# A change to a kernel

A Trainium2 kernel in raw Bass. Each change is traced through the code before it is run; then its result is given, and at the end why.

## The inputs

The reference program's inputs, by name, type and shape:

~~~text
L0_attn_x: float32 [2, 1024, 128]
L0_attn_W_attn: float32 [128, 384]
L0_attn_b_attn: float32 [384]
L0_attn_W_proj: float32 [128, 128]
L0_attn_b_proj: float32 [128]
L0_ffn_weight: float32 [128, 128]
L0_ffn_ln_gamma: float32 [128]
L0_ffn_ln_beta: float32 [128]
L1_attn_Wq: float32 [1024, 128]
L1_attn_Wk: float32 [256, 128]
L1_attn_Wv: float32 [256, 128]
L1_attn_Wo: float32 [128, 1024]
L1_ffn_W_lin: float32 [128, 128]
L1_ffn_b_lin: float32 [128]
L1_ffn_gate_w: float32 [8, 128]
L1_ffn_left: float32 [8, 128, 4]
L1_ffn_right: float32 [8, 4, 128]
~~~

## The kernel

This version passes the check below. Parts that the changes do not touch are left out, as marked.

~~~python
from contextlib import ExitStack
import concourse.bass as bass
from concourse import mybir
F32 = mybir.dt.float32
BF16 = mybir.dt.bfloat16
F32R = mybir.dt.float32r
ALU = mybir.AluOpType
ACT = mybir.ActivationFunctionType
AX = mybir.AxisListType
RED = bass.bass_isa.ReduceOp
P = 128
B, T, C = 2, 1024, 128
NT = B * T // P
TPB = T // P
SPAN = 512
NSPAN = B * T // SPAN
TPS = SPAN // P
H0, D0 = 16, 8
GH = 4
NG = H0 // GH
GROUPS = [(b, g) for b in range(B) for g in range(NG)]
VW = 16
ALIBI_ROWS = 4
PRODUCTS = [(0, 0), (0, 1), (0, 2), (1, 0), (1, 1), (2, 0)]
MAX_K = ALIBI_ROWS + len(PRODUCTS) * D0
EXP_K = MAX_K + 3
HALF = P // 2
PAIRS = GH // 2
STRIP = 32
H1, KV1, D1 = 16, 4, 64
HPG = H1 // KV1
# ... lines 32 to 34 left out
PROJ_OF = [range(0, 4), range(4, 8), range(8, PROJ), range(0)]
V_BY_ACT = 0
SIN_SLOTS, TURN_SLOTS = 3, 4
E1, R1, TOPK = 8, 4, 2
# ... lines 39 to 45 stand in the diff
    WCOLS[_name] = (_at, _at + _n)
    _at += _n
NW = _at
FRONT, MID = WCOLS["bv"][0], WCOLS["q1"][0]
CCOLS = {}
_at = 0
for _name, _n in [("cos", T), ("sin", T), ("decay", H1 * P), ("qdec", QT * P), ("kdec", H1),
                  ("blkdec", 2 * QT)]:
    CCOLS[_name] = (_at, _at + _n)
    _at += _n
NC_ = _at
UNITS = [(0, [(0, 0, 512)]), (0, [(1, 1, 384), (3, 3, 128)]), (0, [(2, 2, 256)]),
         (1, [(0, 4, 512)]), (1, [(1, 4, 512)]), (1, [(2, 4, 512)]), (1, [(3, 4, 512)]),
         (1, [(4, 4, 512)]), (1, [(5, 5, 384), (7, 7, 128)]), (1, [(6, 6, 256)])]
# ... lines 60 to 110 stand in the diff
        def sb(name, shape, dt=F32, c=ctx):
            return c.enter_context(nc.sbuf_tensor(name, shape, dt))
        def sem(name):
            return ctx.enter_context(nc.semaphore(name))
        PS = ctx.enter_context(nc.psum_tensor("PS", [P, 8, 512], F32))
        x_sb = sb("x_sb", [P, NT, C])
        w_sb = sb("w_sb", [P, NW])
        c_sb = sb("c_sb", [P, NC_])
        right_sb = sb("right_sb", [E1 * R1, C])
        W = {n: w_sb[:, a:b] for n, (a, b) in WCOLS.items()}
        K = {n: c_sb[:, a:b] for n, (a, b) in CCOLS.items()}
        xn = sb("xn", [P, NT, C])
        xnT = sb("xnT", [P, B * T])
# ... lines 124 to 127 left out
        rstd2 = sb("rstd2", [P, NT])
        l0 = ExitStack()
        xn2T = sb("xn2T", [P, B * T], c=l0)
        split = ExitStack()
        part_a = sb("part_a", [P, 2, 3, T], BF16, split)
# ... lines 133 to 137 left out
        mrow = sb("mrow", [3 * GH, 2, T], BF16, l0)
        y = xnT[:, T:2 * T].rearrange("p (a n c) -> p a n c", n=TPS, c=C)
        yT = xn[:, TPB:NT, :].rearrange("p (a n) c -> p a (n c)", a=2)
        wq_a, wq_b, wq_c = xn[:, 0, :], xn[:, 1, :], W["ffn0"]
        vaug = sb("vaug", [P, NT, H0, VW], F32, l0)
        q_op = sb("q_op", [P, OP_SLOTS, PAIRS, T], BF16, l0)
        k_op = sb("k_op", [P, OP_SLOTS, PAIRS, T], BF16, l0)
        ops = (q_op, k_op)
        prob = sb("prob", [P, P_SLOTS, GH, SPAN], F32, l0)
# ... lines 147 to 160 stand in the diff
        twT = xn[0:E1 * R1, TPB:NT, :].rearrange("p (s n) c -> p s (n c)", s=2)
        oT = sb("oT", [P, 2, QT, SPAN], F32, l1)
        fT = sb("fT", [P, SPAN], F32, l1)
        vdec = sb("vdec", [P, 2, KV1, HPG, D1], F32, l1)
# ... lines 165 to 184 left out
        kept, top, col = of_spare(NT, 2 * E1), of_spare(NT, 8), of_spare(3, NT)
# ... lines 186 to 188 left out
        s_front, s_mid = sem("s_front"), sem("s_mid")
        s_pick = sem("s_pick")
        s_masks = sem("s_masks")
        s_big = sem("s_big")
# ... lines 193 to 195 left out
        s_std = sem("s_std")
        s_xn = sem("s_xn")
        fillA, freeA = sem("fillA"), sem("freeA")
# ... lines 199 to 202 left out
        s_left = sem("s_left")
        s_unit, s_unit_used = sem("s_unit"), sem("s_unit_used")
        s_scr = [sem(f"s_scr{i}") for i in range(B)]
        s_scr_fixed = sem("s_scr_fixed")
        s_rstd2 = sem("s_rstd2")
# ... lines 208 to 210 left out
        s_gmax = sem("s_gmax")
        s_gall = sem("s_gall")
        s_ffn = sem("s_ffn")
        s_clip = sem("s_clip")
# ... lines 215 to 221 stand in the diff
        s_pv = sem("s_pv")
        s_acc = sem("s_acc")
        s_out = sem("s_out")
        s_glx = sem("s_glx"); s_ex = sem("s_ex"); s_tw = sem("s_tw")
# ... lines 226 to 232 left out
        s_sc, s_sm = sem("s_sc"), sem("s_sm")
        s_kv = sem("s_kv")
        s_state, s_faded = sem("s_state"), sem("s_faded")
        s_o, s_oT = sem("s_o"), sem("s_oT")
# ... lines 237 to 243 stand in the diff
        def all_used(engine, n):
            for parity in range(2):
                engine.wait_ge(s_used[parity], (n - parity + 1) // 2)
        def part_of(m, a):
            i, n = divmod(m, 2)
            b, half = divmod(i, 2)
# ... lines 250 to 300 left out
        OP_EACH = 16 * 4
        SCR_EACH = 16 * 2 * len(PRODUCTS)
        @block.sync
        def _(sp):
# ... lines 305 to 312 stand in the diff
            sp.dma_start(w_sb[:, FRONT:MID], w[:, FRONT:MID]).then_inc(s_mid, 16)
            for b in range(B):
                sp.dma_start(q_scr[b, :, 0:ALIBI_ROWS, :], alibi_q).then_inc(s_scr_fixed, 16)
                for r0, r1, k0 in ((0, ALIBI_ROWS, 0), (MAX_K, EXP_K, ALIBI_ROWS)):
                    rows = alibi_k[k0:k0 + r1 - r0].rearrange("(o r) t -> o r t", o=1)
                    sp.dma_start(k_scr[b, :, r0:r1, :], rows.broadcast_to([H0, r1 - r0, T])).then_inc(s_scr_fixed, 16)
            def store_parts(b):
                for a in range(3):
                    for n in range(2):
                        sp.wait_ge(s_part[a], NSPAN * b + n + 3)
                        for j, product in enumerate(PRODUCTS):
                            if product[n] == a:
                                at = ALIBI_ROWS + D0 * j
                                sp.dma_start((q_scr, k_scr)[n][b, :, at:at + D0, :], parts[b][:, n, a, :]).then_inc(s_scr[b], 16)
            def load_ops(n):
                b, g = GROUPS[n]
                slot = n % OP_SLOTS
                if n >= OP_SLOTS:
                    sp.wait_ge(s_st, GH * NU * (n - OP_SLOTS + 1))
                if n == 1:
                    sp.wait_ge(s_scr_fixed, 16 * 3 * B)
                if n == 1 or n == NG:
                    sp.wait_ge(s_scr[b], SCR_EACH)
                for odd in range(2):
# ... lines 337 to 362 stand in the diff
                    return
                for m in ms:
                    n = PROJ * i + m
                    sp.wait_ge(s_pj_free, PJ_at[("p", i, m)] + 1)
                    if n >= TURN_SLOTS:
                        wait_rotated(sp, n - TURN_SLOTS + 1)
                    for odd in range(2):
                        sp.dma_start(turned[odd:P:2, n % TURN_SLOTS, :], by_sin[1 - odd:P:2, n % SIN_SLOTS, :]).then_inc(s_turned[n % TURN_SLOTS], 16)
            def store_out(i):
                sp.wait_ge(s_pj_free, PJ_at[("back", i)] + 1)
                sp.dma_start(ot[:, TPS * i:TPS * i + TPS, :], x_sb[:, TPS * i:TPS * i + TPS, :]).then_inc(s_out, 16)
# ... lines 374 to 382 left out
        def _(pe):
            mm, tr = nc.tensor.matmul, nc.tensor.transpose
# ... lines 385 to 399 left out
            for i in FIRST:
                pe.wait_ge(s_xn, TPS * (i + 1))
# ... lines 402 to 412 left out
            def item(k):
                kind, n, u = ITEMS[k]
                if k >= 2:
                    used(pe, k - 2)
# ... lines 417 to 450 stand in the diff
                    o = PS[:, ring:ring + 2, :]
                    if kind == "yt":
                        pe.wait_ge(s_acc, 1 + 2 * NG)
                        for m in range(2):
# ... lines 455 to 472 left out
                    else:
                        if kind == "xn2T":
                            pe.wait_ge(s_xn2, TPB * (n + 1))
                        else:
                            pe.wait_ge(s_xn, NT + TPB * (n + 1))
                        for j in range(TPB):
# ... lines 479 to 494 stand in the diff
                        pe.wait_ge(s_exp, k - ST_BANKS + 1)
                at = 0
                for j, i0, nn in UNITS[u][1]:
                    for h in heads:
                        rows = rows_of(h, EXP_K)
# ... lines 500 to 504 left out
            def pv(s):
                n, u = divmod(s, NU)
                b, g = GROUPS[n]
                half, segs = UNITS[u]
                pe.wait_ge(s_exp, GH * (s + 1))
# ... lines 510 to 512 left out
                at = 0
                for j, i0, nn in segs:
                    c0 = P * i0 - SPAN * half
                    for h in range(GH):
                        last = mm(PS[STRIP * h:STRIP * h + VW, 7, c0:c0 + nn], vaug[:, TPB * b + j, g * GH + h, :],
                                  prob[:, s % P_SLOTS, h, at:at + nn], start=(j == 0),
# ... lines 519 to 555 stand in the diff
                for half in range(2):
                    if s < NSTEP:
                        scores(s, range(GH // 2 * half, GH // 2 * (half + 1)))
                    for k in (beside[:len(beside) // 2], beside[len(beside) // 2:])[half]:
# ... lines 560 to 562 left out
            pe.wait_ge(s_exp, GH * NSTEP)
            all_used(pe, len(ITEMS))
            pe.wait_ge(s_acc, 1 + 2 * len(GROUPS))
            pe.wait_ge(s_ffn, 1)
            pe.wait_ge(s_clip, B)
            def turn_heads(i, g):
                b, half = divmod(i, 2)
                ps = unit_d(("yt", i, g))
# ... lines 571 to 574 left out
            def outputs_turned(i):
                ps = unit_a(("yT", i))
# ... lines 577 to 580 left out
            def project(i):
                ps = unit_a(("proj", i))
# ... lines 583 to 585 left out
            def back(i):
                pe.wait_ge(freeA, A_at[("proj", i)] + 1)
                ps = unit_d(("back", i))
# ... lines 589 to 607 left out
            def chunk_vk(c):
# ... lines 609 to 611 left out
                ps = bank7(("vk", c))
# ... lines 613 to 617 left out
            def score_pair(c, pr):
# ... lines 619 to 623 left out
                tiles = slice(HPG * pr, HPG * pr + HPG)
                for n, (k_part, q_part) in enumerate(((k_hi, q_hi), (k_hi, q_lo), (k_lo, q_hi))):
                    for q in range(2):
                        rows = slice(D1 * q, D1 * q + D1)
# ... lines 628 to 631 left out
            def mix(c, pr):
                first = c % TPB == 0
# ... lines 634 to 649 left out
            def kv_sums(c):
# ... lines 651 to 656 left out
                for g in range(KV1):
                    pr, q = divmod(g, 2)
                    last = mm(PS[D1 * q:D1 * q + D1, 6, 256 * pr:256 * pr + 256],
                              vk[:, c % 2, KV1 * D1 + D1 * g:KV1 * D1 + D1 * g + D1],
                              vdec[:, c % 2, g, :, :].rearrange("p h e -> p (h e)"), start=True, stop=True,
                              skip_group_check=True)
# ... lines 663 to 693 left out
            def turn_weighted(i):
                ps = bank7(("twT", i))
# ... lines 696 to 740 left out
        def _(v):
            n_dve = [0]
            vec = nc.vector
            def link(ins):
                n_dve[0] += 1
                ins.then_inc(dve, 1)
                v.wait_ge(dve, n_dve[0])
            def note(ins):
                n_dve[0] += 1
                return ins.then_inc(dve, 1)
            def settle():
                v.wait_ge(dve, n_dve[0])
            def moments(b, eps, load=False):
                tiles = range(TPB * b, TPB * b + TPB)
# ... lines 755 to 775 left out
            def left(m):
                v.wait_ge(s_part[0], m + 1)
                vec.scalar_tensor_tensor(out=rest[:, m, :], in0=PS[:, FRONT_BANK[m], :], scalar=W["bk"] if m % 2 else small[:, 7:8],
                                         in1=part_of(m, 0), op0=ALU.add, op1=ALU.subtract).then_inc(s_left, 1)
            def third(m):
                v.wait_ge(s_part[1], m + 1)
                vec.tensor_tensor(part_of(m, 2), rest[:, m, :], part_of(m, 1), ALU.subtract).then_inc(s_part[2], 1)
            moments(0, 1e-5, load=True)
            v.wait_ge(s_front, 16)
            vec.tensor_scalar(W["attn"][:, 0:C], W["attn"][:, 0:C], float(D0) ** -0.5, None, ALU.mult).then_inc(s_wq, 1)
            vec.tensor_scalar(small[:, 7:8], W["bq"], float(D0) ** -0.5, None, ALU.mult).then_inc(s_wq, 1)
# ... lines 787 to 791 left out
                left(m)
                third(m - 1)
            third(NSPAN - 1)
            normalise(1, 1)
# ... lines 796 to 803 stand in the diff
                link(vec.tensor_reduce(small[:, 0:1], W["ffn0"], AX.X, ALU.add, apply_absolute_value=True))
                vec.tensor_reduce(small[:, 1:2], xn2T[:, :], AX.X, ALU.max, apply_absolute_value=True).then_inc(s_gmax, 1)
            def ternary():
                v.wait_ge(s_gall, 2)
# ... lines 808 to 817 left out
                vec.tensor_scalar(wq_c[:, :], wq_b[:, :], small[:, 6:7], None, ALU.mult).then_inc(s_ffn, 1)
            def quantise():
                top_q = 128.0 - 1e-5
                for h in range(B):
                    cs = slice(T * h, T * h + T)
                    link(vec.tensor_scalar(xn2T[:, cs], xn2T[:, cs], small[:, 5:6], top_q, ALU.mult, ALU.min))
                    vec.tensor_scalar(xn2T[:, cs], xn2T[:, cs], -top_q, None, ALU.max).then_inc(s_clip, 1)
            vec.memset(PS[:, 7, :], 0.0).then_inc(s_acc, 1)
            def item(k):
                kind, n, u = ITEMS[k]
                if kind in BY_ACT:
                    return
                v.wait_ge(s_item, k + 1)
# ... lines 831 to 850 stand in the diff
                        if m == 0:
                            note(ins)
                    ins.then_inc(done, 1)
# ... lines 854 to 860 stand in the diff
                    vec.tensor_copy(xnT[:, T * n:T * n + T], both.rearrange("p a c -> p (a c)")).then_inc(done, 1)
# ... lines 862 to 867 stand in the diff
                return vec.tensor_tensor(y[:, i % 2, :, GH * D0 * g:GH * D0 * (g + 1)].rearrange("p n (h d) -> p n h d", d=D0),
                                         ps[:, :, 0:D0].rearrange("p (n h) d -> p n h d", h=GH),
                                         rden[:, g % 2, :].rearrange("p (n h a) -> p n h a", h=GH, a=1)
                                         .broadcast_to([P, TPS, GH, D0]), ALU.mult)
            def add_to_x(i, ps):
                xs = x_sb[:, TPS * i:TPS * i + TPS, :]
# ... lines 874 to 885 stand in the diff
                if s == FFN_STEP:
                    largest()
                if s == FFN_STEP + 2:
                    ternary()
                    quantise()
            def after_attention():
                v.wait_ge(s_big, 48)
# ... lines 893 to 930 left out
            def rope(i, ms):
                if i == NSPAN:
                    return
                for m in ms:
# ... lines 935 to 943 left out
                    dst = kr[:, i % 2, m, :] if m < 2 else qr[:, i % 2, m - 2, :]
                    note(vec.tensor_tensor(dst, PS[:, k % 2, :], K["cos"][:, t], ALU.mult))
                    if n >= SIN_SLOTS:
                        q, slot = divmod(n - SIN_SLOTS, TURN_SLOTS)
# ... lines 948 to 956 left out
            def low_parts(c, pairs):
# ... lines 958 to 961 left out
                for pr in pairs:
# ... lines 963 to 965 left out
                    tiles = slice(HPG * pr, HPG * pr + HPG)
# ... lines 967 to 971 left out
            def advance(c):
# ... lines 973 to 978 left out
                for q in range(2):
                    rows = slice(D1 * q, D1 * q + D1)
                    new = PS[rows, 6, :].rearrange("p (k e) -> p k e", e=D1)
                    dst = state[rows, (c + 1) % 2, :, rows]
# ... lines 983 to 1024 left out
        def _(a):
            sca = nc.scalar
            def wait_a(name):
                k = A_at[name]
                a.wait_ge(fillA, k + 1)
                return PS[:, bank_a(k)[0], :]
# ... lines 1031 to 1034 left out
            bias = (small[:, 7:8], W["bk"])
# ... lines 1036 to 1044 left out
            for m in range(NSPAN):
                a.wait_ge(s_qk, m + 1)
                sca.activation(part_of(m, 0), PS[:, FRONT_BANK[m], :], ACT.Identity, bias=bias[m % 2]).then_inc(s_part[0], 1)
# ... lines 1048 to 1051 left out
            def item(k):
                kind, n, u = ITEMS[k]
                if kind not in BY_ACT:
                    return
                ring = 3 + 2 * (k % 2)
                a.wait_ge(s_item, k + 1)
                if kind == "prep":
                    pair, o = divmod(u, 2)
# ... lines 1060 to 1067 stand in the diff
            for k, (name, i) in enumerate(UB):
                a.wait_ge(s_unit, k + 1)
# ... lines 1070 to 1075 stand in the diff
                             ps.rearrange("p (n h d) -> p n h d", n=TPS, d=D0)).then_inc(s_unit_used, 1)
                else:
                    m = 2 * i + "qk".index(name)
                    a.wait_ge(s_part[2], NSPAN)
                    sca.activation(rest[:, m - NSPAN, :], ps, ACT.Identity, bias=bias[m % 2]).then_inc(s_unit_used, 1)
                    a.wait_ge(s_unit_used, k + 1)
                    sca.copy(part_of(m, 0), rest[:, m - NSPAN, :]).then_inc(s_part[0], 1)
# ... lines 1083 to 1088 left out
            def acc(s):
                n, u = divmod(s, NU)
                if u in (2, 9):
                    a.wait_ge(s_pv, s + 1)
                    half = UNITS[u][0]
# ... lines 1094 to 1096 left out
            for s in range(NSTEP + 1):
# ... lines 1098 to 1108 left out
                        item(k)
                if s:
                    acc(s - 1)
                if s == LN1_STEP:
# ... lines 1113 to 1119 stand in the diff
                    return
                i, ch = divmod(c, TPS)
                t = slice(P * ch, P * ch + P)
                for pr in pairs:
# ... lines 1124 to 1129 left out
                    tiles = slice(HPG * pr, HPG * pr + HPG)
                    sca.copy(q_hi[:, c % 2, tiles, :], qr[:, i % 2, tiles, t]).then_inc(s_hi, 1)
                    if pr == 0:
                        sca.copy(k_hi[:, c % 2, :, :], kr[:, i % 2, :, t]).then_inc(s_hi, 1)
# ... lines 1134 to 1168 left out
            for c in range(NCH):
# ... lines 1170 to 1190 left out
                if c == GATE_CHUNK:
                    a.wait_ge(s_glx, 1)
                    sca.activation(ex[:, :, :], ex[:, :, :], ACT.Exp).then_inc(s_ex, 1)
# ... lines 1194 to 1198 left out
        def _(g_):
            po = nc.gpsimd
            po.memset(vaug[:, :, :, :], 0.0).then_inc(s_vaug, 1)
            g_.wait_ge(s_vaug, 1)
            po.memset(vaug[:, :, :, D0:D0 + 1], 1.0).then_inc(s_vaug, 1)
            for m in range(NSPAN, 2 * NSPAN):
                left = rest[:, m - NSPAN, :]
                g_.wait_ge(s_part[0], m + 1)
                po.tensor_tensor(left, left, part_of(m, 0), ALU.subtract).then_inc(s_left, 1)
                g_.wait_ge(s_part[1], m + 1)
# ... lines 1209 to 1228 stand in the diff
                    g_.wait_ge(s_unit, UB_AT["xnT", SECOND[-1]] + 1)
                po.tensor_scalar(xn[:, j, :], xn[:, j, :], rstd2[:, j:j + 1], None, ALU.mult).then_inc(s_xn2, 1)
            def whole_sums():
                g_.wait_ge(s_gmax, 1)
# ... lines 1233 to 1240 stand in the diff
                        if at == 0:
                            g_.wait_ge(s_exp, GH * (s + 1))
                        blk = prob[:, s % P_SLOTS, :, at:at + P]
# ... lines 1244 to 1251 stand in the diff
                    whole_sums()
            g_.wait_ge(s_acc, 1 + 2 * len(GROUPS))
            g_.wait_ge(s_big, 48)
            po.memset(state[:, :, :, :], 0.0).then_inc(s_zero, 1)
            def rotate(i, ms):
                if i == NSPAN:
                    return
                for m in ms:
                    n = PROJ * i + m
                    g_.wait_ge(s_turned[n % TURN_SLOTS], 32 * (n // TURN_SLOTS + 1))
                    dst, done = (kr[:, i % 2, m, :], s_kr) if m < 2 else (qr[:, i % 2, m - 2, :], s_qr)
                    po.tensor_tensor(dst, dst, turned[:, n % TURN_SLOTS, :], ALU.add).then_inc(done, 1)
# ... lines 1264 to 1306 left out
def _layer_1_constants():
# ... lines 1308 to 1317 left out
    tiles = _tile_heads()
# ... lines 1319 to 1322 left out
    return np.concatenate([parts[n].astype(np.float32) for n in CCOLS], axis=1)
def _layer_0_constants():
    import numpy as np
    bf = lambda v: (v.astype(np.float32).view(np.uint32) >> 16).astype(np.uint16)
    t = np.arange(T)
    coarse, fine = t // 4 * 4, t % 4
    one = np.ones(T)
    k_rows = np.stack([coarse, fine, one, one, one, one, one])
# ... lines 1331 to 1337 stand in the diff
            for j, product in enumerate(PRODUCTS):
                for o in range(2):
                    chosen[D0 * h + d, o, pair, product[o], at + ALIBI_ROWS + D0 * j + d] = 1.0
        for r in range(ALIBI_ROWS):
            chosen[ALIBI_ROWS * h + r, 0, pair, 3, at + r] = 1.0
# ... lines 1343 to 1352 stand in the diff
    from concourse.bass_utils import run_bass_kernel_spmd
    a = {k: np.asarray(v) for k, v in inputs.items()}
    wq, wk, wv, wo = (a["L1_attn_" + n] for n in ("Wq", "Wk", "Wv", "Wo"))
    def paired(wt, heads):
        return wt.reshape(heads, 2, D1 // 2, C).transpose(0, 2, 1, 3).reshape(heads * D1, C)
    heads = _tile_heads().reshape(-1)
    by_tile = lambda wt: wt.reshape(H1, D1, -1)[heads].reshape(H1 * D1, -1)
    col = lambda v: v.reshape(C, 1)
    parts = {
        "ident": np.eye(P, dtype=np.float32), "attn": a["L0_attn_W_attn"], "proj": a["L0_attn_W_proj"], "ffn0": a["L0_ffn_weight"],
        "q1": by_tile(paired(wq, H1)).T, "k1": paired(wk, KV1).T, "v1": wv.T,
        "wo1": by_tile(wo.T).reshape(QT, P, C).transpose(1, 0, 2).reshape(P, QT * C),
        "lin1": a["L1_ffn_W_lin"].T,
# ... lines 1366 to 1372 stand in the diff
        "x_dram": np.ascontiguousarray(a["L0_attn_x"].reshape(B * T, C)),
        "w_dram": np.ascontiguousarray(np.concatenate([parts[n] for n in WCOLS], axis=1)),
        "right_dram": np.ascontiguousarray(a["L1_ffn_right"].reshape(E1 * R1, C)),
        "const_dram": _layer_1_constants(), "alibi_q_dram": q_rows, "alibi_k_dram": k_rows, "masks_dram": masks, "chosen_dram": chosen,
    }
    nc = bacc.Bacc("TRN2", target_bir_lowering=False, num_devices=1)
    args = [nc.dram_tensor(n, v.shape, mybir.dt.from_np(v.dtype), kind="ExternalInput").ap() for n, v in arrays.items()]
    args.append(nc.dram_tensor("out_dram", (B * T, C), F32, kind="ExternalOutput").ap())
# ... lines 1381 to 1383 left out
~~~

## The check

Each version is built for the chip and then run in the instruction-level simulator with its race detector on. The run must end, and the outputs must be finite and agree with the reference within bounds. A version can fail by a data race, a semaphore race, a deadlock, NaN or inf, wrong values, a read of memory that it has not written, or a refusal by the build. The simulator fills memory that was never written with NaN and refuses most reads of bytes that still belong to an earlier tile.

## Change 1, to the kernel above

~~~diff
--- before.py
+++ after.py
@@ -39,7 +39,7 @@
 GL = E1 + E1 * R1
 WCOLS = {}
 _at = 0
-for _name, _n in [("ident", P), ("attn", 3 * C), ("bq", 1), ("bk", 1), ("bv", C), ("lng", 1), ("lnb", 1),
+for _name, _n in [("ident", P), ("attn", 3 * C), ("bq", 1), ("bk", 1), ("bv", 1), ("lng", 1), ("lnb", 1),
                   ("bproj", 1), ("ffn0", C), ("proj", C), ("q1", H1 * D1),
                   ("k1", KV1 * D1), ("v1", KV1 * D1), ("wo1", QT * C), ("lin1", C),
                   ("gl1", GL), ("blin", 1)]:
@@ -60,51 +60,66 @@
 NU = len(UNITS)
 NSTEP = NU * len(GROUPS)
 UNIT_W = [sum(n for _, _, n in segs) for _, segs in UNITS]
-ROUNDS = [[(7, 0, 4, 0)], [(7, 4, 4, 0)], [(6, 0, 4, 0)], [(6, 4, 3, 0), (0, 0, 1, 3)], [(5, 0, 4, 0)],
-          [(5, 4, 2, 0), (1, 0, 2, 2)], [(4, 0, 4, 0)], [(4, 4, 1, 0), (2, 0, 3, 1)], [(3, 0, 4, 0)]]
-MAXIMA = {7: (0, 8), 6: (8, 15), 0: (15, 16), 5: (16, 22), 1: (22, 24), 4: (24, 29), 2: (29, 32), 3: (32, 36)}
-NR = len(ROUNDS)
+DIAGONALS = {0: (3, 1, 0, 2), 3: (4, 5, 6, 7)}
+ROUNDS = [[(i, i, 1, at) for at, i in enumerate(DIAGONALS[0])],
+          [(1, 0, 1, 0), (3, 0, 3, 1)], [(2, 0, 2, 0), (6, 4, 2, 2)],
+          [(i, i, 1, at) for at, i in enumerate(DIAGONALS[3])],
+          [(7, 0, 4, 0)], [(7, 4, 3, 0), (5, 0, 1, 3)], [(5, 1, 4, 0)], [(4, 0, 4, 0)], [(6, 0, 4, 0)]]
+PLACE = {0: 4, 1: 0, 2: 8, 4: 12, 5: 16, 6: 20, 7: 24, 8: 28}
+MAXIMA = [{0: (6, 7, 1), 1: (0, 6, 5), 2: (7, 10, 1), 3: (1, 5, 1)},
+          {4: (24, 28, 1), 5: (19, 24, 1), 6: (28, 33, 1), 7: (12, 19, 1)}]
+NR, NR0 = len(ROUNDS), 3
 NMAX = NR * PAIRS
-NPART = 4 * NR
+MAX_OF = [(p, r) for rs in (range(NR0), range(NR0, NR)) for p in range(PAIRS) for r in rs]
+NPART = 33
 P_SLOTS = 3
 ST_BANKS = 3
 OP_SLOTS = 3
-FIRST_ITEMS = 28
-ITEM_RATE = 2.5
-LEAD = 14
-TAIL_STEP = NSTEP - LEAD - 1
+FIRST_ITEMS = 18
+ITEM_RATE = 5
+SOON, FULL_STEP = 32, 69
 WARM = 6
 def item_stream():
+    finish = [("yt", 0, 0), ("yt", 0, 1), ("yt", 1, 0), ("yT", 0, 0), ("yt", 1, 1), ("proj", 0, 0),
+              ("yT", 1, 0), ("back", 0, 0), ("proj", 1, 0), ("back", 1, 0)]
     out = [("prep", 0, w) for w in range(2 * PAIRS)]
     for n in range(len(GROUPS)):
         for u in range(NMAX):
             out.append(("max", n, u))
             if u == 2 and n:
-                out.append(("turn", n - 1, 0))
-    out += [("xn2T", b, 0) for b in range(B)] + [("turn", len(GROUPS) - 1, 0)]
-    return out, out + [("yt", 0, 0), ("yt", 0, 1), ("yt", 1, 0), ("yT", 0, 0), ("yt", 1, 1), ("proj", 0, 0),
-                       ("yT", 1, 0), ("back", 0, 0), ("proj", 1, 0), ("back", 1, 0), ("xn1T", 0, 0)]
-MAIN_ITEMS, ITEMS = item_stream()
+                out.append(("turn", n - 1, 1))
+            if u == NR0 * PAIRS + 2:
+                out.append(("turn", n, 0))
+            if u == 5 and n in (NG - 1, NG):
+                out.append(("xn2T", n - NG + 1, 0))
+            if n > NG and u % 2 and (n, u) >= (NG + 1, 3) and finish:
+                out.append(finish.pop(0))
+            if (n, u) == (NG + 2, 15):
+                out.append(("xn1T", 0, 0))
+    return out + [("turn", len(GROUPS) - 1, 1)]
+ITEMS = item_stream()
 PREP = 2 * PAIRS
-TURN_AT = {n: k for k, (kind, n, _) in enumerate(ITEMS) if kind == "turn"}
+TURN_AT = {(n, u): k for k, (kind, n, u) in enumerate(ITEMS) if kind == "turn"}
 ITEM_AT = {(kind, n): k for k, (kind, n, u) in enumerate(ITEMS) if u == 0}
-LAST_MAX = {n: k for k, (kind, n, u) in enumerate(ITEMS) if kind == "max" and u == NMAX - 1}
+LAST_MAX = {(n, u >= NR0 * PAIRS): k for k, (kind, n, u) in enumerate(ITEMS)
+            if kind == "max" and u in (NR0 * PAIRS - 1, NMAX - 1)}
 BY_ACT = ("prep", "turn")
 TRI = []
 for _s in range(NSTEP):
     TRI.append((TRI[-1] if TRI else 0) + sum(i0 == j for j, i0, _ in UNITS[_s % NU][1]))
-TAIL = len(ITEMS) - len(MAIN_ITEMS)
-LN1_STEP = TAIL_STEP + TAIL
+PACED = [k for k, (kind, _, _) in enumerate(ITEMS) if kind in ("prep", "max", "turn")]
 def items_of_step(s):
     def upto(s):
-        return min(len(MAIN_ITEMS), FIRST_ITEMS + int(ITEM_RATE * s), (s + LEAD) * len(MAIN_ITEMS) // NSTEP) \
-            + (TAIL if s == NSTEP - 1 else min(TAIL - 1, max(0, s - TAIL_STEP)))
+        n = len(PACED)
+        n_paced = min(n, FIRST_ITEMS + ITEM_RATE * s, SOON + max(0, s - 2) * (n - SOON) // (FULL_STEP - 2))
+        return PACED[n_paced] if n_paced < n else len(ITEMS)
     return range(upto(s - 1) if s else 0, upto(s))
 def step_of(k):
     return next(s for s in range(NSTEP) if k in items_of_step(s))
 X2_STEP = NU
-FFN_STEP = step_of(len(MAIN_ITEMS) - 1) + 1
-SPLIT_STEP = {step_of(k): n for n, k in LAST_MAX.items()}
+FFN_STEP = step_of(ITEM_AT["xn2T", 1]) + 1
+LN1_STEP = step_of(ITEM_AT["back", 1]) + 1
+SPLIT_STEP = {at: step_of(k) for at, k in LAST_MAX.items()}
 def build(nc, x, w, wright, consts, alibi_q, alibi_k, masks, chosen, out):
     alibi_q, alibi_k, masks, chosen = (v.bitcast(BF16) for v in (alibi_q, alibi_k, masks, chosen))
     with ExitStack() as ctx:
@@ -147,14 +162,15 @@
         sT = sb("sT", [P, 2, SPAN], F32, l0)
         rden = sb("rden", [P, 2, TPS * GH], F32, l0)
         pmax = sb("pmax", [P, GH, NPART], F32, l0)
+        dneg = sb("dneg", [P, GH, TPS], F32, l0)
         rmax = sb("rmax", [P, GH, TPB], F32, l0)
         rleft = sb("rleft", [P, 2, GH, TPB], F32, l0)
         mpart = sb("mpart", [P, TPB, GH, 3], BF16, l0)
         masks_sb = sb("masks_sb", [P, 2, P], BF16, l0)
         ident_b, causal_b = masks_sb[:, 0, :], masks_sb[:, 1, :]
-        small = sb("small", [P, 8], F32, l0)
-        pick = sb("pick", [STRIP, 2, PAIRS, 4, P], BF16, l0)
-        fixed = sb("fixed", [STRIP, T], BF16, l0)
+        small = sb("small", [P, 9], F32, l0)
+        pick = sb("pick", [P, 2, PAIRS, 4, P], BF16, l0)
+        fixed = sb("fixed", [P, T], BF16, l0)
         l0.close()
         l1 = ExitStack()
         faded = xn[:, 0:QT, :]
@@ -215,7 +231,7 @@
         s_item = sem("s_item")
         s_used = [sem(f"s_used{i}") for i in range(2)]
         s_rmax, s_split, s_mpart = sem("s_rmax"), sem("s_split"), sem("s_mpart")
-        s_mop = [sem(f"s_mop{i}") for i in range(2)]
+        s_mop = [[sem(f"s_mop{i}{j}") for j in range(2)] for i in range(2)]
         s_st = sem("s_st")
         s_exp = sem("s_exp")
         s_tri = sem("s_tri")
@@ -237,7 +253,7 @@
         RA, RD = [], []
         FIRST = range(NSPAN // B)
         SECOND = range(NSPAN // B, NSPAN)
-        UB = [("xnT", i) for i in SECOND] + [(name, i) for i in SECOND for name in "qk"] + [("v", i) for i in range(NSPAN)]
+        UB = [("xnT", i) for i in SECOND] + [(name, i) for i in SECOND for name in "qk"] + [("v", i) for i in range(NSPAN)] + [("bias", 0)]
         UB_AT = {n: k for k, n in enumerate(UB)}
         def used(engine, k):
             engine.wait_ge(s_used[k % 2], k // 2 + 1)
@@ -305,8 +321,9 @@
             xt = x.rearrange("(n p) c -> p n c", p=P)
             for i in range(NSPAN):
                 sp.dma_start(x_sb[:, TPS * i:TPS * i + TPS, :], xt[:, TPS * i:TPS * i + TPS, :]).then_inc(s_x[i], 16)
+                if i == 0:
+                    sp.dma_start(w_sb[:, 0:FRONT], w[:, 0:FRONT]).then_inc(s_front, 16)
                 if i == 1:
-                    sp.dma_start(w_sb[:, 0:FRONT], w[:, 0:FRONT]).then_inc(s_front, 16)
                     sp.dma_start(pick[:, :, :, :].rearrange("p o q a c -> p (o q a c)"), chosen[:, 0:16 * P]).then_inc(s_pick, 16)
                     sp.dma_start(fixed[:, :], chosen[:, 16 * P:]).then_inc(s_pick, 16)
             sp.dma_start(masks_sb[:, :, :], masks).then_inc(s_masks, 16)
@@ -337,26 +354,31 @@
                     for op, scr, rows in ((q_op, q_scr, MAX_K), (k_op, k_scr, EXP_K)):
                         src = scr[b, GH * g + odd:GH * g + GH:2, :, :].rearrange("h r t -> r h t")
                         sp.dma_start(op[rows_of(odd, rows), slot, :, :], src).then_inc(s_op[slot], 16)
-            def load_m(n):
+            def load_m(n, half):
                 slot = n % OP_SLOTS
-                used(sp, TURN_AT[n])
+                cs = slice(SPAN * half, SPAN * half + SPAN)
+                used(sp, TURN_AT[n, half])
                 for h in range(GH):
                     at = rows_of(h, 0).start + MAX_K
-                    sp.dma_start(q_op[at:at + 3, slot, h // 2, :],
-                                 mrow[3 * h:3 * h + 3, n % 2, :]).then_inc(s_mop[n % 2], 16)
+                    sp.dma_start(q_op[at:at + 3, slot, h // 2, cs],
+                                 mrow[3 * h:3 * h + 3, n % 2, cs]).then_inc(s_mop[n % 2][half], 16)
             store_parts(0)
             load_ops(1)
+            load_m(0, 0)
             load_ops(2)
-            load_m(0)
             store_parts(1)
+            load_m(0, 1)
+            load_m(1, 0)
+            load_m(1, 1)
             sp.dma_start(w_sb[:, MID:], w[:, MID:]).then_inc(s_big, 16)
-            sp.dma_start(c_sb[:, :], consts).then_inc(s_big, 16)
-            sp.dma_start(right_sb[:, :], wright).then_inc(s_big, 16)
-            load_m(1)
             for n in range(2, len(GROUPS)):
+                load_m(n, 0)
                 if n + 1 < len(GROUPS):
                     load_ops(n + 1)
-                load_m(n)
+                load_m(n, 1)
+                if n == 2:
+                    sp.dma_start(c_sb[:, :], consts).then_inc(s_big, 16)
+                    sp.dma_start(right_sb[:, :], wright).then_inc(s_big, 16)
             ot = out.rearrange("(n p) c -> p n c", p=P)
             def turn_halves(i, ms):
                 if i == NSPAN:
@@ -417,34 +439,31 @@
                 ring = 3 + 2 * (k % 2)
                 if kind == "prep":
                     pair, o = divmod(u, 2)
-                    rows = slice(0, GH * D0)
                     for a in (3, 0, 1, 2):
                         if a < 3:
                             pe.wait_ge(s_part[a], o + 3)
                         for half in range(2):
                             cs = slice(SPAN * half, SPAN * half + SPAN)
-                            last = mm(PS[:, ring + half, :], pick[:, o, pair, a, :], fixed[:, cs] if a == 3 else part_a[rows, o, a, cs],
+                            last = mm(PS[:, ring + half, :], pick[:, o, pair, a, :], fixed[:, cs] if a == 3 else part_a[:, o, a, cs],
                                       start=(a == 3), stop=(a == 2), skip_group_check=True)
                     last.then_inc(s_item, 1)
                 elif kind == "max":
                     slot = n % OP_SLOTS
-                    pair, r = divmod(u, NR)
+                    pair, r = MAX_OF[u]
                     if n == 0 and r == 0:
                         for w_ in range(2 * pair, 2 * pair + 2):
                             used(pe, w_)
                     elif u == 0:
                         pe.wait_ge(s_op[slot], OP_EACH * (n // OP_SLOTS + (slot > 0)))
-                    diagonal = [at + nb - 1 for i, j, nb, at in ROUNDS[r] if j + nb == i + 1]
                     for t, (i, j, nb, at) in enumerate(ROUNDS[r]):
                         for odd in range(2):
                             rows = rows_of(odd, MAX_K)
                             last = mm(PS[:, ring + odd, P * at:P * (at + nb)], q_op[rows, slot, pair, P * i:P * i + P],
-                                      k_op[rows, slot, pair, P * j:P * (j + nb)], start=(t == 0), stop=not diagonal,
+                                      k_op[rows, slot, pair, P * j:P * (j + nb)], start=(t == 0), stop=(r not in DIAGONALS),
                                       skip_group_check=True)
-                    for odd in range(2 if diagonal else 0):
-                        first, step = diagonal[0], diagonal[-1] - diagonal[0] or 1
-                        o = PS[:, ring + odd, :].rearrange("p (b c) -> p b c", c=P)[:, first:diagonal[-1] + 1:step, :]
-                        last = mm(o, ident_b, causal_b.rearrange("p (o c) -> p o c", o=1).broadcast_to([P, len(diagonal), P]),
+                    for odd in range(2 if r in DIAGONALS else 0):
+                        last = mm(PS[:, ring + odd, :].rearrange("p (b c) -> p b c", c=P), ident_b,
+                                  causal_b.rearrange("p (o c) -> p o c", o=1).broadcast_to([P, TPS, P]),
                                   start=False, stop=True, skip_group_check=True)
                     last.then_inc(s_item, 1)
                 elif kind != "turn":
@@ -479,16 +498,16 @@
                             last = tr(o[:, j // TPS, P * (j % TPS):P * (j % TPS) + P], xn[:, TPB * n + j, :], W["ident"])
                     last.then_inc(s_item, 1)
                 else:
-                    pe.wait_ge(s_mpart, n + 1)
+                    pe.wait_ge(s_mpart, 2 * n + u + 1)
                     o = PS[0:3 * GH, ring, :].bitcast(BF16)
-                    for i in range(TPB):
-                        last = tr(o[:, P * i:P * i + P], mpart[:, i, :, :].rearrange("p h a -> p (h a)"), ident_b)
+                    for i in range(TPS):
+                        last = tr(o[:, P * i:P * i + P], mpart[:, TPS * u + i, :, :].rearrange("p h a -> p (h a)"), ident_b)
                     last.then_inc(s_item, 1)
             def scores(s, heads):
                 n, u = divmod(s, NU)
                 slot = n % OP_SLOTS
-                if u == 0 and heads[0] == 0:
-                    pe.wait_ge(s_mop[n % 2], 16 * GH * (n // 2 + 1))
+                if u in (0, 3) and heads[0] == 0:
+                    pe.wait_ge(s_mop[n % 2][int(u == 3)], 16 * GH * (n // 2 + 1))
                 for h in heads:
                     k = GH * s + h
                     if k >= ST_BANKS:
@@ -519,37 +538,48 @@
                                   stop=(u in (2, 9)), skip_group_check=True)
                     at += nn
                 last.then_inc(s_pv, 1)
-            def unit_b(k):
+            def unit_b(k, part):
                 if k >= len(UB):
                     return
                 name, i = UB[k]
-                if k >= 3:
-                    pe.wait_ge(s_unit_used, k - 2)
                 ps = PS[:, k % 3, :]
-                if k == 0:
-                    pe.wait_ge(s_left, NSPAN)
+                tiles = range(TPS // 2 * part, TPS // 2 * (part + 1))
+                cols = slice(SPAN // 2 * part, SPAN // 2 * (part + 1))
+                if part == 0:
+                    if k == 0:
+                        pe.wait_ge(s_left, NSPAN)
+                    if k >= 3:
+                        pe.wait_ge(s_unit_used, k - 2)
+                    if name == "xnT":
+                        pe.wait_ge(s_xn, TPS * (i + 1))
+                    elif name == "bias":
+                        pe.wait_ge(s_mid, 16)
+                    elif i in SECOND:
+                        pe.wait_ge(s_unit_used, UB_AT["xnT", i] + 1)
                 if name == "xnT":
-                    pe.wait_ge(s_xn, TPS * (i + 1))
-                    for j in range(TPS):
+                    for j in tiles:
                         last = tr(ps[:, P * j:P * j + P], xn[:, TPS * i + j, :], W["ident"])
+                elif name == "v":
+                    for j in tiles:
+                        last = mm(ps[:, P * j:P * j + P], xnT[:, SPAN * i + P * j:SPAN * i + P * j + P],
+                                  W["attn"][:, 2 * C:3 * C], start=True, stop=True)
+                elif name == "bias":
+                    if part == 0:
+                        return
+                    last = mm(ps[:, 0:1], W["proj"], W["bv"], start=True, stop=True)
                 else:
-                    if i in SECOND:
-                        pe.wait_ge(s_unit_used, UB_AT["xnT", i] + 1)
-                    if name == "v":
-                        pe.wait_ge(s_mid, 16)
-                        for j in range(TPS):
-                            mm(ps[:, P * j:P * j + P], xnT[:, SPAN * i + P * j:SPAN * i + P * j + P],
-                               W["attn"][:, 2 * C:3 * C], start=True, stop=False, skip_group_check=True)
-                            last = mm(ps[:, P * j:P * j + P], W["ident"], W["bv"], start=False, stop=True,
-                                      skip_group_check=True)
-                    else:
-                        cols = slice(C * "qk".index(name), C * "qk".index(name) + C)
-                        last = mm(ps, W["attn"][:, cols], xnT[:, SPAN * i:SPAN * i + SPAN], start=True, stop=True)
-                last.then_inc(s_unit, 1)
+                    n = "qk".index(name)
+                    last = mm(ps[:, cols], W["attn"][:, C * n:C * n + C],
+                              xnT[:, SPAN * i + cols.start:SPAN * i + cols.stop], start=True, stop=True)
+                if part == 1:
+                    last.then_inc(s_unit, 1)
+            n_piece = 0
             for k in items_of_step(0):
                 item(k)
-                if k >= PREP:
-                    unit_b(k - PREP)
+                for _ in range(2 if k >= PREP else 0):
+                    unit_b(*divmod(n_piece, 2))
+                    n_piece += 1
+            assert n_piece >= 2 * len(UB)
             pe.wait_ge(s_unit_used, len(UB))
             for s in range(NSTEP + 1):
                 beside = items_of_step(s) if 0 < s < NSTEP else ()
@@ -796,8 +826,6 @@
             link(vec.tensor_tensor(rstd2[:, :], rstd[:, :], rstd[:, :], ALU.mult))
             link(vec.tensor_tensor(rstd2[:, :], rstd2[:, :], mv[:, :, 1], ALU.mult))
             vec.tensor_scalar(std[:, :], rstd2[:, :], 1e-3, None, ALU.add).then_inc(s_var, 1)
-            v.wait_ge(s_std, B + 1)
-            vec.reciprocal(rstd2[:, :], rstd2[:, :]).then_inc(s_rstd2, 1)
             def largest():
                 for b in range(B):
                     used(v, ITEM_AT["xn2T", b])
@@ -831,20 +859,13 @@
                 ring, done = 3 + 2 * (k % 2), s_used[k % 2]
                 both = PS[:, ring:ring + 2, :]
                 if kind == "max":
-                    pair, r = divmod(u, NR)
-                    vec.tensor_reduce(pmax[:, 2 * pair:2 * pair + 2, 4 * r:4 * r + 4],
-                                      both.rearrange("p a (b c) -> p a b c", c=P), AX.X, ALU.max).then_inc(done, 1)
-                    if u == NMAX - 1:
-                        used(v, k)
-                        if n:
-                            v.wait_ge(s_mpart, n)
-                        for i, (a, b_) in MAXIMA.items():
-                            last = vec.tensor_reduce(rmax[:, :, i], pmax[:, :, a:b_], AX.X, ALU.max, negate=True)
-                            if i != 3:
-                                note(last)
-                        settle()
-                        last.then_inc(s_rmax, 1)
-                        v.wait_ge(s_rmax, n + 1)
+                    pair, r = MAX_OF[u]
+                    of_pair = slice(2 * pair, 2 * pair + 2)
+                    dst = pmax[:, of_pair, PLACE[r]:PLACE[r] + TPS] if r in PLACE else dneg[:, of_pair, :]
+                    vec.tensor_reduce(dst, both.rearrange("p a (b c) -> p a b c", c=P), AX.X, ALU.max,
+                                      negate=(r not in PLACE)).then_inc(done, 1)
+                    if (n, 0) in LAST_MAX and k in (LAST_MAX[n, 0], LAST_MAX[n, 1]):
+                        maxima(n, int(k == LAST_MAX[n, 1]), k)
                 elif kind == "yt":
                     for m in range(2):
                         ins = normalise_heads(n, 2 * u + m, both[:, m, :])
@@ -854,7 +875,7 @@
                 elif kind == "yT":
                     vec.tensor_copy(yT[:, n % 2, :], both[:, 0, :]).then_inc(done, 1)
                 elif kind == "proj":
-                    vec.tensor_scalar(sT[:, n % 2, :], both[:, 0, :], W["bproj"], None, ALU.add).then_inc(done, 1)
+                    vec.tensor_scalar(sT[:, n % 2, :], both[:, 0, :], small[:, 8:9], None, ALU.add).then_inc(done, 1)
                 elif kind == "back":
                     add_to_x(n, both[:, 0, :]).then_inc(done, 1)
                 elif kind == "xn1T":
@@ -862,6 +883,24 @@
                 elif kind == "xn2T":
                     vec.tensor_scalar(xn2T[:, T * n:T * n + T], both.rearrange("p a c -> p (a c)"), W["lng"], W["lnb"],
                                       ALU.mult, ALU.add).then_inc(done, 1)
+            def maxima(n, half, k):
+                used(v, k)
+                if k:
+                    used(v, k - 1)
+                if n:
+                    v.wait_ge(s_mpart, 2 * n + half - 1)
+                if half == 0:
+                    note(vec.tensor_reduce(pmax[:, :, 32], pmax[:, :, 10:12], AX.X, ALU.max))
+                for i, (a, b_, step) in MAXIMA[half].items():
+                    last = vec.tensor_reduce(rmax[:, :, i], pmax[:, :, a:b_:step], AX.X, ALU.max, negate=True)
+                    if half == 1 or i != 3:
+                        note(last)
+                if half == 1:
+                    settle()
+                    last = vec.tensor_tensor(rmax[:, :, TPS:], rmax[:, :, TPS:], dneg[:, :, :], ALU.min)
+                last.then_inc(s_rmax, 1)
+                v.wait_ge(s_rmax, 2 * n + half + 1)
+                settle()
             def normalise_heads(i, g, ps):
                 ps = ps.rearrange("p (m w) -> p m w", w=STRIP)
                 link(vec.reciprocal(rden[:, g % 2, :], ps[:, :, D0]))
@@ -874,12 +913,15 @@
                 return vec.tensor_tensor(xs, ps.rearrange("p (n c) -> p n c", n=TPS), xs, ALU.add)
             for k in items_of_step(0):
                 item(k)
+            v.wait_ge(s_std, B + 1)
+            vec.reciprocal(rstd2[:, :], rstd2[:, :]).then_inc(s_rstd2, 1)
             for s in range(NSTEP + 1):
                 if 0 < s < NSTEP:
                     for k in items_of_step(s):
                         item(k)
                 if s == LN1_STEP:
-                    all_used(v, len(ITEMS) - 1)
+                    for i in FIRST:
+                        used(v, ITEM_AT["back", i])
                     moments(0, 1e-5)
                 if s == LN1_STEP + 1:
                     normalise(0, B + 1)
@@ -1060,8 +1102,9 @@
                     sca.copy(ops[o][:, 0, pair, :], PS[:, ring:ring + 2, :].rearrange("p a t -> p (a t)")).then_inc(s_used[k % 2], 1)
                 else:
                     if n >= 2:
-                        a.wait_ge(s_mop[n % 2], 16 * GH * (n // 2))
-                    sca.copy(mrow[:, n % 2, :], PS[0:3 * GH, ring, :].bitcast(BF16)).then_inc(s_used[k % 2], 1)
+                        a.wait_ge(s_mop[n % 2][u], 16 * GH * (n // 2))
+                    sca.copy(mrow[:, n % 2, SPAN * u:SPAN * u + SPAN],
+                             PS[0:3 * GH, ring, :].bitcast(BF16)[:, 0:SPAN]).then_inc(s_used[k % 2], 1)
             for k in items_of_step(0)[:PREP]:
                 item(k)
             root(B, rstd2)
@@ -1070,6 +1113,8 @@
                 ps = PS[:, k % 3, :]
                 if name == "xnT":
                     sca.copy(xnT[:, SPAN * i:SPAN * i + SPAN], ps).then_inc(s_unit_used, 1)
+                elif name == "bias":
+                    sca.activation(small[:, 8:9], ps[:, 0:1], ACT.Identity, bias=W["bproj"]).then_inc(s_unit_used, 1)
                 elif name == "v":
                     a.wait_ge(s_vaug, 2)
                     sca.copy(vaug[:, TPS * i:TPS * i + TPS, :, 0:D0],
@@ -1113,7 +1158,7 @@
                     root(B + 1, tiles=range(TPB))
             for i in SECOND:
                 sca.copy(yT[:, i % 2, :], wait_a(("yT", i))).then_inc(freeA, 1)
-                sca.activation(sT[:, i % 2, :], wait_a(("proj", i)), ACT.Identity, bias=W["bproj"]).then_inc(freeA, 1)
+                sca.activation(sT[:, i % 2, :], wait_a(("proj", i)), ACT.Identity, bias=small[:, 8:9]).then_inc(freeA, 1)
             a.wait_ge(s_big, 48)
             def high_parts(c, pairs):
                 if c == NCH:
@@ -1209,20 +1254,26 @@
                 g_.wait_ge(s_left, m + 1)
                 po.tensor_tensor(part_of(m, 2), left, part_of(m, 1), ALU.subtract).then_inc(s_part[2], 1)
             n_split = [0]
-            def split_maxima(n):
+            def split_maxima(n, half):
                 def link(ins):
                     n_split[0] += 1
                     ins.then_inc(s_split, 1)
                     g_.wait_ge(s_split, n_split[0])
-                mp = mpart[:, :, :, :].rearrange("p i h a -> p h i a")
-                g_.wait_ge(s_rmax, n + 1)
+                tiles = slice(TPS * half, TPS * half + TPS)
+                mp = mpart[:, tiles, :, :].rearrange("p i h a -> p h i a")
+                whole, left0, left1 = rmax[:, :, tiles], rleft[:, 0, :, tiles], rleft[:, 1, :, tiles]
+                g_.wait_ge(s_rmax, 2 * n + half + 1)
                 if n:
-                    used(g_, TURN_AT[n - 1])
-                link(po.tensor_copy(mp[:, :, :, 0], rmax[:, :, :]))
-                link(po.tensor_tensor(rleft[:, 0], rmax[:, :, :], mp[:, :, :, 0], ALU.subtract))
-                link(po.tensor_copy(mp[:, :, :, 1], rleft[:, 0]))
-                link(po.tensor_tensor(rleft[:, 1], rleft[:, 0], mp[:, :, :, 1], ALU.subtract))
-                po.tensor_copy(mp[:, :, :, 2], rleft[:, 1]).then_inc(s_mpart, 1)
+                    used(g_, TURN_AT[n - 1, half])
+                link(po.tensor_copy(mp[:, :, :, 0], whole))
+                link(po.tensor_tensor(left0, whole, mp[:, :, :, 0], ALU.subtract))
+                link(po.tensor_copy(mp[:, :, :, 1], left0))
+                link(po.tensor_tensor(left1, left0, mp[:, :, :, 1], ALU.subtract))
+                po.tensor_copy(mp[:, :, :, 2], left1).then_inc(s_mpart, 1)
+            def split_at(s):
+                for (n, half), at in SPLIT_STEP.items():
+                    if at == s:
+                        split_maxima(n, half)
             def normalise_again(j):
                 if j == 0:
                     g_.wait_ge(s_rstd2, 1)
@@ -1233,8 +1284,8 @@
                 po.partition_all_reduce(small[:, 2:3], small[:, 0:1], P, RED.add).then_inc(s_gall, 1)
                 po.partition_all_reduce(small[:, 3:4], small[:, 1:2], P, RED.max).then_inc(s_gall, 1)
             for s in range(NSTEP):
-                if s == 0 and 0 in SPLIT_STEP:
-                    split_maxima(SPLIT_STEP[0])
+                if s == 0:
+                    split_at(0)
                 at = 0
                 for j, i0, nn in UNITS[s % NU][1]:
                     if i0 == j:
@@ -1244,8 +1295,8 @@
                         po.affine_select(out=blk, in_=blk, compare_op=ALU.is_ge, fill=0.0, base=0,
                                          pattern=[[0, GH], [1, P]], channel_multiplier=-1).then_inc(s_tri, 1)
                     at += nn
-                if s and s in SPLIT_STEP:
-                    split_maxima(SPLIT_STEP[s])
+                if s:
+                    split_at(s)
                 if X2_STEP <= s < X2_STEP + NT:
                     normalise_again(s - X2_STEP)
                 if s == FFN_STEP:
@@ -1331,7 +1382,7 @@
     q_rows = np.stack([[s * one, s * one, -s * coarse, -s * fine] for s in 0.5 ** np.arange(1, H0 + 1)])
     row = np.arange(P)
     masks = np.stack([np.eye(P), np.where(row[None, :] > row[:, None], -1e30, 0.0)], axis=1)
-    chosen = np.zeros((STRIP, 2, PAIRS, 4, P))
+    chosen = np.zeros((P, 2, PAIRS, 4, P))
     for h in range(GH):
         pair, at = h // 2, HALF * (h % 2)
         for d in range(D0):
@@ -1343,10 +1394,10 @@
             chosen[ALIBI_ROWS * GH + r, 1, pair, 3, at + r] = 1.0
         for r in range(3):
             chosen[ALIBI_ROWS * (GH + 1) + r, 1, pair, 3, at + MAX_K + r] = 1.0
-    fixed = np.zeros((STRIP, T))
+    fixed = np.zeros((P, T))
     fixed[0:ALIBI_ROWS * GH] = q_rows[0:GH].reshape(-1, T)
     fixed[ALIBI_ROWS * GH:ALIBI_ROWS * (GH + 1) + 3] = k_rows
-    return bf(q_rows), bf(k_rows), bf(masks), bf(np.concatenate([chosen.reshape(STRIP, -1), fixed], axis=1))
+    return bf(q_rows), bf(k_rows), bf(masks), bf(np.concatenate([chosen.reshape(P, -1), fixed], axis=1))
 def kernel(**inputs):
     import numpy as np
     import concourse.bacc as bacc
@@ -1366,7 +1417,7 @@
         "gl1": np.concatenate([a["L1_ffn_gate_w"].T, a["L1_ffn_left"].transpose(1, 0, 2).reshape(C, E1 * R1)], axis=1),
         "bq": col(a["L0_attn_b_attn"][:C]), "bk": col(a["L0_attn_b_attn"][C:2 * C]),
         "bproj": col(a["L0_attn_b_proj"]), "lng": col(a["L0_ffn_ln_gamma"]), "lnb": col(a["L0_ffn_ln_beta"]),
-        "blin": col(a["L1_ffn_b_lin"]), "bv": np.broadcast_to(a["L0_attn_b_attn"][2 * C:], (P, C)),
+        "blin": col(a["L1_ffn_b_lin"]), "bv": col(a["L0_attn_b_attn"][2 * C:]),
     }
     q_rows, k_rows, masks, chosen = _layer_0_constants()
     arrays = {
~~~

### Trace

1. Hunks in order.
- `WCOLS`: `bv` shrinks from 128 columns to 1.
- `DIAGONALS`, `ROUNDS`, `PLACE`, `MAXIMA`, `MAX_OF`, `item_stream` and pacing: the row-maximum plan is cut into two query halves, and items are reordered.
- SBUF: `dneg` is new, `small` has 9 columns, and `pick` and `fixed` use 128 partitions.
- `s_mop` becomes 2x2. `UB` gains `("bias", 0)`.
- SP: the front load is earlier; `load_m(n, half)`; the constants load later.
- PE: `prep` over 128 rows, new rounds, half turns, `unit_b(k, part)`.
- DVE: `maxima`, reciprocal moved, `proj` uses `small[:, 8:9]`, LN1 wait narrowed.
- ACT: half `mrow` copy, bias unit, new bias operand.
- GpSimd: `split_maxima(n, half)`. Host: shapes of `chosen` and `bv`.

2. Space. `pmax` goes from 576 to 528 bytes, `dneg` adds 64, `small` adds 4, and `w_sb` loses 508. `pick` and `fixed` keep their bytes per partition. This closes.

3. Do the new columns name the right blocks?
- Round 0 at 4..7 holds diagonals of tiles 3, 1, 0, 2. Round 1 at 0..3 holds tile 1 block 0 and tile 3 blocks 0-2. Round 2 at 8..11 holds tile 2 blocks 0,1 and tile 6 blocks 4,5.
- `MAXIMA[0]`: tile 0 col 6; tile 1 cols 0,5 (`0:6:5`); tile 2 cols 7,8,9; tile 3 cols 1..4. All correct.
- Half 1: tile 7 is 12..18, tile 5 is 19..23, tile 4 is 24..27, tile 6 is 28..31 plus col 32, the maximum of `10:12`.
- Round 3 is absent from `PLACE`, so it goes negated into `dneg` in order 4..7. `ALU.min` of two negated maxima is the negated maximum. The values close.

4. PSUM bits in a round: `start=(t == 0)` clears the bank, and later blocks at other columns overwrite clear bits. The causal matmul with `start=False` adds over all 512 columns. The PSUM page of the Trainium skill states exactly this add-or-overwrite rule. Closed.

5. DVE hazards in `maxima`. Both parities are waited by `used(v, k)` and `used(v, k - 1)`; at u=5 and u=17 item k-1 is a `max`, so no ACT item is met. Before half 0 of n, `s_mpart >= 2n-1` means split (n-1,0) is done; before half 1, 2n means (n-1,1). Half 1 notes every reduce and settles before the `min`; the trailing wait and `settle()` order the next `pmax` writes. Closed.

6. Step 0. Four preps are 0..3, max u=0..8 are 4..12, turn(0,0) is 13. `upto(0)` = min(18, 32) = 18, giving items 0..17. Non-prep items number 14, so 28 pieces against 2*11=22; the assert holds.

7. Can item 13 deadlock? PE waits `s_mpart >= 1`. GpSimd first finishes the second-batch parts, which need UB units 2..5; unit k-4 follows item k, so these are issued by item 9. `maxima(0,0)` runs at item 9. ACT reaches the turn after all 11 units; unit 10 follows item 14, and item 15 is the first that needs `used(13)`. It closes with no item to spare. ACT's step-0 remainder is in left-out lines; in the earlier version too, scores of step 0 needed a step-0 turn.

8. Pacing. The paced list is 4+144+16=164. Group n>=1 starts at 23+20(n-1). Turn(n,0) is at 13+20n and turn(n,1) at 26+20n.
- n=0: turn 26 is in step 2 (23..27), needed at step 3. Its split is at step 1.
- n=1: 33 in step 4, needed at 10; 46 in step 10, needed at 13.
- n=4: 93 in step 34, needed at 40; 106 in step 41, needed at 43.
- n=7: 153 in step 64, needed at 70; 163 in step 69, needed at 73.

9. Is a turn ever in the step of its own split? The gap is 4 positions at about 2 per step, except at the end: max(7,17) is 162 and turn(7,1) is 163, both in step 69. GpSimd at s=69 (unit 9, diagonal) waits `s_exp >= 280` before `split_at`. PE has two items beside: `max` after heads 0,1 and `turn` after heads 2,3. All scores of step 69 are thus issued before PE waits for `s_mpart` 16. The ACT loop's lines are partly left out; with exps in the same halves it closes.

10. SP order. `load_ops(3)` follows `load_m(2,0)` (turn position 53, step 14) and waits for group 0's scores (step 9). max(3,0) is position 63, step 19. `load_ops(7)` needs group 4 (step 49) and turn(6,0); max(7,0) is position 143, step 59. No cycle.

11. `s_mop[n%2][half]`: each load adds 64. Turn (n,u) waits 64*(n//2) before overwriting `mrow`, so loads n and n+2 of one half never overlap. PE waits 64*(n//2+1) at u=0 and u=3; units 0..2 read query half 0 only, while `load_m(n,1)` writes the other columns. Closed.

12. GpSimd `mpart` write: `used(g_, TURN_AT[n - 1, half])` protects the same tiles; PE reads `mpart[:, TPS * u + i]` after 2n+u+1. Matching.

13. Early finishing items. xn2T(0) is in step 22, needing 8 `s_xn2` made by step 17; xn2T(1) in step 32, needing 16 by step 25. FFN_STEP is 33, `ternary` at 35. yt(0,0) is after max(5,3), step 41, and needs `s_acc` 9; `acc(39)` is in step 40. back(0) is step 49, back(1) step 51, so LN1 is 52 and `normalise` 53; xn1T is step 58. Stage inputs lie at least two items back, and the cumulative `used(pe, k - 2)` covers them. `wq_a`, `wq_b` in `xn` tiles 0,1 are dead before step 53.

14. Prep over 128 rows: `part_a` rows 32..127 are written by the full-height `part_of` writes; `pick` and `fixed` come from 128-row arrays with zeros there. The width 2*2*4*128 = 16*P matches. Nothing unwritten is read.

15. Bias. Softmax weights sum to one, so `bv` may move to proj^T bv + `bproj`. `mm(ps[:, 0:1], W["proj"], W["bv"])` gives that, after `s_mid`. ACT writes `small[:, 8:9]`; PE waits `s_unit_used` 11 before any later `proj`, ordering DVE's read.

16. Does the late ACT read of `small[:, 8:9]`, in the `SECOND` loop, meet layer-1 data? `small` is in `l0`, whose bytes `l1` reuses; `W["bproj"]` was not. `sT`, less than 4 KiB before `small` as printed, is written by the same activation and read later still by `back`. The placement of the `l1` buffers is left out, so no overwrite is shown; this stays the one open risk.

17. The moved reciprocal precedes GpSimd's `s_rstd2` wait at step 10. `s_unit` increments only at part 1, so half-filled banks are not read.

18. Weighing: values, counts and schedules agree. The riskiest new accesses are the late `small[:, 8:9]` read, whose write is closed by `pe.wait_ge(s_unit_used, len(UB))`, and the step-69 turn, closed by its place in the second half. The forecast is a pass.

Verdict before the run: it passes the check (chance of passing: 77 in 100).

### Result

The version passed the check. It also gave the right result on a Trainium2 chip.

## Why change 1 passed

A near version failed with a semaphore race:

~~~text
SemaphoreRace: SP (I-218) increments semaphore 147:s_mop1 from 448 to 464 and is not ordered after PE (I-2662)'s wait for it >= 448, which can be met by SP (I-213) (incremented it to 400), SP (I-214) (incremented it to 416), SP (I-215) (incremented it to 432), SP (I-216) (incremented it to 448) and also by SP (I-214) (incremented it to 416), SP (I-215) (incremented it to 432), SP (I-216) (incremented it to 448) and this update: on hardware the wait may pass after either.
~~~

From that version to this one:

~~~diff
--- before.py
+++ after.py
@@ -232,5 +232,5 @@
         s_used = [sem(f"s_used{i}") for i in range(2)]
         s_rmax, s_split, s_mpart = sem("s_rmax"), sem("s_split"), sem("s_mpart")
-        s_mop = [sem(f"s_mop{i}") for i in range(2)]
+        s_mop = [[sem(f"s_mop{i}{j}") for j in range(2)] for i in range(2)]
         s_st = sem("s_st")
         s_exp = sem("s_exp")
@@ -362,5 +362,5 @@
                     at = rows_of(h, 0).start + MAX_K
                     sp.dma_start(q_op[at:at + 3, slot, h // 2, cs],
-                                 mrow[3 * h:3 * h + 3, n % 2, cs]).then_inc(s_mop[n % 2], 16)
+                                 mrow[3 * h:3 * h + 3, n % 2, cs]).then_inc(s_mop[n % 2][half], 16)
             store_parts(0)
             load_ops(1)
@@ -508,5 +508,5 @@
                 slot = n % OP_SLOTS
                 if u in (0, 3) and heads[0] == 0:
-                    pe.wait_ge(s_mop[n % 2], 16 * GH * (n // 2 * 2 + (1 if u == 0 else 2)))
+                    pe.wait_ge(s_mop[n % 2][int(u == 3)], 16 * GH * (n // 2 + 1))
                 for h in heads:
                     k = GH * s + h
@@ -1103,5 +1103,5 @@
                 else:
                     if n >= 2:
-                        a.wait_ge(s_mop[n % 2], 16 * GH * (n // 2 * 2 - 1 + u))
+                        a.wait_ge(s_mop[n % 2][u], 16 * GH * (n // 2))
                     sca.copy(mrow[:, n % 2, SPAN * u:SPAN * u + SPAN],
                              PS[0:3 * GH, ring, :].bitcast(BF16)[:, 0:SPAN]).then_inc(s_used[k % 2], 1)
~~~

The easiest place to break is the pair of half loads of one group. `load_m(n, half)` issues four DMAs of 16, so each half adds 64. The counter is now `s_mop[n % 2][half]`, and PE waits for `16 * GH * (n // 2 + 1)` on that half's own semaphore.

In the near version both halves fed `s_mop[n % 2]`. For n = 7, unit 0, PE's wait was 64 * 7 = 448. I-213 to I-216 are load (7,0), taking the counter from 384 to 448; I-218 is likely the first DMA of load (7,1). I-214, I-215, I-216 and I-218 together also reach 448, with I-213 still in flight, so scores could read stale rows.

Only n = 7 is exposed. Turn (7,1) sits in step 69, before PE's wait in step 70; every other turn (n,1) is issued in or after step 10n, behind that wait. With split counters, load (n+2, half) follows a turn that PE issues after its wait for (n, half).

The rule is in the message, and the Trainium skill's DMA page says the same: DMAs in flight that share a semaphore can fill each other's count.

The trace in hindsight. The forecast was right, and step 11 decided it: separate counts of 64 per half, and loads n and n+2 of one half kept apart. It checked the `mrow` overwrite but did not spell out PE's wait against the next load; turn (7,0) in step 64 and turn (7,1) in step 69 follow the waits of n = 5 in steps 50 and 53.

Step 8: "turn(n,1) at 26+20n" fails for n = 7, where it gives 166; the position is 163, as the same step later uses. Step 9: "except at the end" is false; max position 9 and turn (0,0) at 13 are both in step 0.

Steps 7, 9 and 16 leaned on left-out lines. The result settles their doubts: no deadlock, and no harmful overwrite of `small[:, 8:9]`.

To carry over. When one transfer is split into halves that are waited for separately, check whether the second half's DMAs can be issued before the first half's wait has passed and before the first half's DMAs have completed; if so, give each half its own semaphore, or hold the second half's DMAs back until that wait has passed or those DMAs have completed. Test the last group separately, since pacing may move its items ahead of that wait.
